# A change to a kernel

A Trainium2 kernel in raw Bass. Each change is traced through the code before it is run; then its result is given, and at the end why.

## The inputs

From the reference program:

~~~python
kernel_name = 'mk_macaron_d2_jaxref_r8_2c658b'
~~~

The reference program's inputs, by name, type and shape:

~~~text
L0_attn_x: float32 [8, 512, 128]
L0_attn_ln_gamma: float32 [128]
L0_attn_ln_beta: float32 [128]
L0_attn_in_proj_w: float32 [128, 512]
L0_attn_conv_w: float32 [256, 4]
L0_attn_conv_b: float32 [256]
L0_attn_x_proj_w: float32 [256, 40]
L0_attn_dt_proj_w: float32 [8, 256]
L0_attn_dt_proj_b: float32 [256]
L0_attn_A_log: float32 [256, 16]
L0_attn_D: float32 [256]
L0_attn_out_proj_w: float32 [256, 128]
L0_attn_glu_w: float32 [128, 256]
L0_attn_glu_b: float32 [256]
L0_ffn_W_gate: float32 [128, 8]
L0_ffn_W1: float32 [8, 128, 512]
L0_ffn_b1: float32 [8, 512]
L0_ffn_W2: float32 [8, 512, 128]
L0_ffn_b2: float32 [8, 128]
L1_attn_Wqkv: float32 [384, 128]
L1_attn_bqkv: float32 [384]
L1_attn_Wout: float32 [128, 128]
L1_attn_bout: float32 [128]
L1_ffn_w1s: float32 [128, 512]
L1_ffn_w2s: float32 [128, 512]
L1_ffn_w3s: float32 [512, 128]
L1_ffn_W1: float32 [8, 128, 512]
L1_ffn_W2: float32 [8, 128, 512]
L1_ffn_W3: float32 [8, 512, 128]
L1_ffn_Wg: float32 [128, 8]
~~~

## The kernel

This version passes the check below. Parts that the changes do not touch are left out, as marked.

~~~python
import math
from contextlib import ExitStack
import numpy as np
import concourse.bass as bass
from concourse import mybir
F32 = mybir.dt.float32
F32R = mybir.dt.float32r
ALU = mybir.AluOpType
ACT = mybir.ActivationFunctionType
AX = mybir.AxisListType
NSEQ, SEQ, D = 8, 512, 128
P = 128
NT = SEQ // P
EPS = 1e-5
E = 8
HID = 512
HC = HID // P
INNER, NST, RANK, TAPS = 256, 16, 8, 4
NH = INNER // P
# ... lines 20 to 27 left out
        self.sem, self.base, self.unit = sem, base, unit
        self.place = {name: k + 1 for k, name in enumerate(steps)}
    def at(self, rnd, step=None):
        k = self.place[step] if step is not None else 1
        return self.base + self.unit * (rnd * len(self.place) + k)
class Signals:
    def __init__(self, nc, ctx):
        self.nc, self.ctx, self.sems, self.held = nc, ctx, {}, {}
    def count(self, name, rounds=1, steps=("",), unit=1):
        if name not in self.sems:
            self.sems[name] = self.ctx.enter_context(self.nc.semaphore(name))
            self.held[name] = 0
        base = self.held[name]
        self.held[name] += unit * rounds * len(steps)
        return Count(self.sems[name], base, steps, unit)
    def dma(self, name, rounds=1, steps=("",)):
        return self.count(name, rounds, steps, 16)
def tokens(dram, g):
    return dram[g * SEQ:(g + 1) * SEQ, :].rearrange("(k p) d -> p k d", p=P)
def tokens_at(t0):
    return slice(t0 * NT, t0 * NT + NT)
def every(pieces):
    for _ in pieces:
        pass
def ln_tiles(sb, tag=""):
    return dict(stats=sb("stats" + tag, [P, NT, 6]), mv=sb("mv" + tag, [P, NT, 2]), sd=sb("sd" + tag, [P, NT]),
                rs=sb("rs" + tag, [P, NT]), nm=sb("nm" + tag, [P, NT]), tick=sb("tick" + tag, [P, 1]))
# ... lines 55 to 83 left out
        x = eng.tensor_scalar(dst[:, k, :], src[:, k, :], T["mv"][:, k, 0:1], T["rs"][:, k:k + 1], ALU.subtract, ALU.mult)
# ... lines 85 to 90 left out
    eng.matmul(out, ahi, bhi, start=True, stop=False)
    eng.matmul(out, ahi, blo, start=False, stop=False)
    return eng.matmul(out, alo, bhi, start=False, stop=True)
def consts(nc, S, sb):
    C = dict(ident=sb("ident", [P, P]), eps=sb("eps", [P, 1]), minus_half=sb("minus_half", [P, 1]), one=sb("one", [P, 1]), pow2=sb("pow2", [P, E]))
    zeroed = S.count("ident_zeroed")
    def pool(eng):
        eng.memset(C["ident"][:], 0.0).then_inc(zeroed.sem)
        eng.wait_ge(zeroed.sem, zeroed.at(0))
        eng.affine_select(out=C["ident"][:], in_=C["ident"][:], compare_op=ALU.not_equal, fill=1.0,
                          base=0, pattern=[[-1, P]], channel_multiplier=1)
# ... lines 102 to 109 left out
def ffn0_weights(a):
    return dict(up=lambda e: a["L0_ffn_W1"][e], down=lambda e: a["L0_ffn_W2"][e].rearrange("(c p) d -> p c d", p=P),
                gate=a["L0_ffn_W_gate"], b1=a["L0_ffn_b1"].rearrange("e (c p) -> (e c) p", p=P), b2=a["L0_ffn_b2"])
class Bank:
    def __init__(self, psum):
        self.psum, self.free = psum, None
    def wait(self, eng):
        if self.free is not None:
            eng.wait_ge(*self.free)
class Side:
    def __init__(self, eng, pieces, places, back=-1):
        self.eng, self.pieces, self.places, self.back, self.begun = eng, pieces, places, back, {}
    def step(self, v):
        s, j = divmod(v, E * HC)
        s -= self.back
        if 0 <= s < NSEQ:
            if s not in self.begun:
                self.begun[s] = self.pieces(self.eng, s)
# ... lines 128 to 140 stand in the diff
    W["raw_ld"] = [S.dma(f"f0_raw{r}_loaded", 2) for r in range(4)]
    W["dn_ld"] = [S.dma(f"f0_down{r}_loaded", 2) for r in range(4)]
    W["split"] = S.count("f0_weights_split", E, ("hi", "lo"))
    W["b1_T"], W["b1_at"] = S.count("f0_b1_turned"), S.count("f0_b1_ready")
    split, raw_ld = W["split"], W["raw_ld"]
    def sync_small(eng):
        eng.dma_start(W["wg"][:], w["gate"]).then_inc(W["small"].sem, 16)
        eng.dma_start(W["b1_rows"][:], w["b1"]).then_inc(W["small"].sem, 16)
        eng.dma_start(W["b2"][:], w["b2"]).then_inc(W["small"].sem, 16)
    def sync_experts(eng):
# ... lines 151 to 166 stand in the diff
    NJ, NR, LEAD = E * HC, 3, 2
    END = NSEQ * NJ
    T = ln_tiles(sb, tag)
    xn, xT = sb("xn" + tag, [P, NT, D]), sb("xT" + tag, [P, SEQ])
# ... lines 171 to 177 left out
    n = "f0" + tag
    pd = S.count(n + "_prep_dve", NSEQ, ("stats", "mv", "lo", "lg", "top", "sel", "sub", "pick", "sum", "rec", "mk"))
    pa = S.count(n + "_prep_act", NSEQ, ("out", "xT", "hi", "exp"))
    pq = S.count(n + "_prep_pool", NSEQ, ("eps", "neg", "rs", "nm"))
    pp = S.count(n + "_prep_pe", NSEQ, ("T", "gate"))
    up_done, relu, y_done = S.count(n + "_up_done", END), S.count(n + "_relu_done", END), S.count(n + "_down_done", END)
    acc_done = S.count(n + "_acc_done", NSEQ * E)
    bias_p, bias_a, bias_d = S.count(n + "_bias_pe", NSEQ, ("T", "mm")), S.count(n + "_bias_act", NSEQ), S.count(n + "_bias_dve", NSEQ)
    PREP_PE, PREP_ACT, PREP_POOL = (25, 27), (24, 25, 25, 28), (23,)
    PREP_DVE = (22, 22, 26, 27, 27, 27, 27, 29, 29, 29, 29)
    SLOTS = range(-12, END + 7)
    def prep_pool(eng, s):
        norm_scales(eng, T, C, pd.sem, pd.at(s, "mv"), pq, s, ("eps", "neg", "rs", "nm"))
        yield
    def prep_pe(eng, s):
        q = s % 2
        eng.wait_ge(pa.sem, pa.at(s, "out"))
        XB.wait(eng)
        transposes(eng, XB.psum, xn, C["ident"]).then_inc(pp.sem)
        XB.free = (pd.sem, pd.at(s, "lo"))
        yield
        eng.wait_ge(pa.sem, pa.at(s, "xT"))
        if s == 0:
            eng.wait_ge(W["small"].sem, W["small"].at(0, "b2"))
        XB.wait(eng)
        for k in range(NT):
            x = eng.matmul(XB.psum[:, k * E:(k + 1) * E], xT[:, k * P:(k + 1) * P], W["wg"][:], start=True, stop=True)
        x.then_inc(pp.sem)
        XB.free = (pd.sem, pd.at(s, "lg"))
        yield
    def prep_act(eng, s):
        q = s % 2
        if s >= 1:
            eng.wait_ge(pp.sem, pp.at(s - 1, "T"))
# ... lines 212 to 214 left out
        if s >= 1:
            eng.wait_ge(pp.sem, pp.at(s - 1, "gate"))
        eng.wait_ge(pp.sem, pp.at(s, "T"))
        eng.copy(xT[:], XB.psum[:]).then_inc(pa.sem)
        yield
        if s >= 2:
            eng.wait_ge(up_done.sem, up_done.at((s - 1) * NJ - 1))
        eng.copy(xT_hi[q][:], XB.psum[:]).then_inc(pa.sem)
# ... lines 223 to 226 left out
    def prep_dve(eng, s):
# ... lines 228 to 231 left out
        eng.wait_ge(pd.sem, pd.at(s, "stats"))
# ... lines 233 to 246 left out
        second, first = top[:, :, 1:2].to_broadcast([P, NT, E]), top[:, :, 0:1].to_broadcast([P, NT, E])
# ... lines 248 to 263 left out
        eng.scalar_tensor_tensor(mk[q][:], ex[:], 0.5 / E, den[:, :, None].to_broadcast([P, NT, E]), ALU.mult, ALU.mult).then_inc(pd.sem)
        yield
    def pe(eng):
        side = Side(eng, prep_pe, PREP_PE)
        for v in SLOTS:
            if 0 <= v < END:
# ... lines 270 to 272 left out
                if j == 0:
                    eng.wait_ge(pd.sem, pd.at(s, "lo"))
                if s == 0 and c == 0:
                    eng.wait_ge(W["split"].sem, W["split"].at(e, "lo"))
                H.wait(eng)
                three(eng, H.psum[:], W["up_hi"][:, e, h], W["up_lo"][:, e, h], xT_hi[q][:], xT_lo[q][:]).then_inc(up_done.sem)
                H.free = (relu.sem, relu.at(v))
            if LEAD <= v < END + LEAD:
# ... lines 281 to 284 left out
                if s == 0 and c == 0:
                    eng.wait_ge(W["dn_ld"][e % 4].sem, W["dn_ld"][e % 4].at(e // 4))
# ... lines 287 to 289 left out
                for k in range(NT):
                    t = slice(k * P, (k + 1) * P)
                    x = eng.matmul(Y.psum[:, t], hf[r][:, t], W["dn"][:, e, c, :], start=c == 0 and k == 0, stop=c == HC - 1 and k == NT - 1, skip_group_check=True)
                x.then_inc(y_done.sem)
                if c == HC - 1:
                    Y.free = (acc_done.sem, acc_done.at(J // HC))
            s, j = divmod(v, NJ)
            if 0 <= s < NSEQ and j == 2:
                eng.wait_ge(pd.sem, pd.at(s, "mk"))
                XB.wait(eng)
                for k in range(NT):
                    x = eng.transpose(XB.psum[0:E, k * P:(k + 1) * P], mk[s % 2][:, k, :], C["ident"][:])
                x.then_inc(bias_p.sem)
                XB.free = (bias_a.sem, bias_a.at(s))
            if 0 <= s < NSEQ and j == 4:
                XB.wait(eng)
                for k in range(NT):
                    x = eng.matmul(XB.psum[:, k * P:(k + 1) * P], mkT[:, k * P:(k + 1) * P], W["b2"][:], start=True, stop=True)
                x.then_inc(bias_p.sem)
                XB.free = (bias_d.sem, bias_d.at(s))
            side.step(v)
            yield
    def act(eng):
        side = Side(eng, prep_act, PREP_ACT)
        for v in SLOTS:
            s, j = divmod(v, NJ)
            if 0 <= v < END:
                e, c = divmod(j, HC)
                if v == 0:
                    eng.wait_ge(W["b1_at"].sem, W["b1_at"].at(0))
                if v >= NR:
                    eng.wait_ge(y_done.sem, y_done.at(v - NR))
                eng.wait_ge(up_done.sem, up_done.at(v))
                eng.activation(hf[v % NR][:], HB[hbank(v)].psum[:], ACT.Relu, bias=W["b1"][:, e, c:c + 1]).then_inc(relu.sem)
                if j == 3:
                    if s >= 1:
                        eng.wait_ge(bias_p.sem, bias_p.at(s - 1, "mm"))
                    eng.wait_ge(bias_p.sem, bias_p.at(s, "T"))
                    eng.copy(mkT[:], XB.psum[0:E, :]).then_inc(bias_a.sem)
            side.step(v)
            yield
    def dve(eng):
        side = Side(eng, prep_dve, PREP_DVE)
        for v in SLOTS:
            J = v - LEAD - late
            s, j = divmod(J, NJ)
            if 0 <= J < END:
                e, c = divmod(j, HC)
                q = s % 2
                if c == HC - 1:
# ... lines 340 to 351 left out
                if j == HC:
                    eng.wait_ge(bias_p.sem, bias_p.at(s, "mm"))
                    eng.wait_ge(acc_done.sem, acc_done.at(s * E))
                    eng.tensor_tensor(acc_at(s)[:], acc_at(s)[:], XB.psum[:].rearrange("p (k d) -> p k d", d=D), ALU.add).then_inc(bias_d.sem)
# ... lines 356 to 362 left out
    def x_read(s):
        return pa.sem, pa.at(s, "out")
    def done(s):
        return acc_done.sem, acc_done.at(s * E + E - 1)
    return dict(pe=pe, act=act, dve=dve, pool=pool, x_read=x_read, done=done, slots=SLOTS, spent=[xT[:], hf[0][:], hf[1][:], hf[2][:]])
def mamba(S, C, sb, a, x_at, x_ready, o_at, o_free, rows_dram, DH, XM):
    NJ, RP, RB, RD = NST * NH, 3, 3, 4
    END, LAG = NSEQ * NJ, 2
# ... lines 371 to 373 left out
    T = ln_tiles(sb, "_m")
    w_in, w_x = sb("w_in", [P, 2 * INNER]), sb("w_x", [P, NH, XW])
    w_dt2, w_out = sb("w_dt2", [RANK, INNER]), sb("w_out", [P, NH, D])
    w_glu, b_glu, ones = sb("w_glu", [P, 2 * D]), sb("b_glu", [1, 2 * D]), sb("ones", [1, P], F32R)
    ones_f, b_hi, b_lo = sb("ones_f", [1, P]), sb("b_hi", [1, 2 * D], F32R), sb("b_lo", [1, 2 * D], F32R)
    rows, cols = sb("rows", [8, P]), sb("cols", [P, 8])
# ... lines 380 to 386 stand in the diff
    ph = [sb(f"ph{r}", [P, SEQ]) for r in range(RP)]
    bt = [sb(f"bt{r}", [P, SEQ]) for r in range(RB)]
    ct = [sb(f"ct{r}", [P, SEQ]) for r in range(RB)]
    db = [sb(f"db{r}", [P, SEQ]) for r in range(RD)]
    y = two("y", [P, NH, SEQ])
# ... lines 392 to 404 stand in the diff
    hs_done, ph_done, ys_done = S.count("m_scan_done", END), S.count("m_ph_done", END), S.count("m_ysum_done", NSEQ * (NJ - NH))
# ... lines 406 to 415 stand in the diff
        return ap.rearrange("(h p) -> h p", p=P)
    def sync_weights(eng):
        eng.dma_start(rows[GAM:GAM + 1, :], row(a["L0_attn_ln_gamma"])).then_inc(vec_ld.sem, 16)
# ... lines 419 to 426 left out
        eng.dma_start(conv_w[:], a["L0_attn_conv_w"].rearrange("(h p) n -> p h n", p=P)).then_inc(mat_ld.sem, 16)
# ... lines 428 to 430 left out
    def spread(eng, tile, s, k, ld):
        eng.dma_start(tile[:], rows_dram[s % 2][k:k + 1, :].to_broadcast([P, SEQ])).then_inc(ld.sem, 16)
    def sync(eng):
        for v in SLOTS:
            s, j = divmod(v, NJ)
            if j == 25 and s + 1 < NSEQ:
                eng.wait_ge(pa.sem, pa.at(s + 1, "x"))
                eng.dma_start(rows_dram[(s + 1) % 2], xdb[RANK:XW, :]).then_inc(kept.sem, 16)
            N = (v + 6) // NH
            if v % NH == 0 and 0 <= N < END // NH:
                if N % NST == 0:
                    eng.wait_ge(kept.sem, kept.at(N // NST))
                if N >= RB:
                    eng.wait_ge(db_done.sem, db_done.at(NH * (N - RB) + 1))
                spread(eng, bt[N % RB], N // NST, N % NST, b_ld[N % RB])
            N = (v + 3) // NH
            if v % NH == 1 and 0 <= N < END // NH:
                if N >= RB:
                    eng.wait_ge(ph_done.sem, ph_done.at(NH * (N - RB) + 1))
                spread(eng, ct[N % RB], N // NST, NST + N % NST, c_ld[N % RB])
            yield
    def pool(eng):
# ... lines 453 to 459 stand in the diff
        eng.tensor_tensor(b_lo[:], b_glu[:], b_hi[:].bitcast(F32), ALU.subtract).then_inc(zeroed.sem)
        side, late = Side(eng, prep_pool, PREP_POOL), Side(eng, tail_pool, TAIL_POOL, 1)
        for v in SLOTS:
            if 0 <= v - LAG < END and (v - LAG) % NJ >= NH:
                ysum(eng, v - LAG)
            if 0 <= v + 3 < END:
# ... lines 466 to 469 left out
    def prep_pool(eng, s):
        q = s % 2
        eng.wait_ge(pd.sem, pd.at(s, "mv"))
        eng.tensor_scalar(both[:, 0, :], T["mv"][:, :, 1], EPS, None, ALU.add).then_inc(pq.sem)
        eng.tensor_scalar(both[:, 1, :], T["mv"][:, :, 1], 1.0 + EPS, EPS * EPS, ALU.mult, ALU.add).then_inc(pq.sem)
        eng.tensor_scalar(nm[:], T["mv"][:, None, :, 0].to_broadcast([P, 2, NT]), -1.0, None, ALU.mult).then_inc(pq.sem)
# ... lines 476 to 478 left out
        eng.tensor_scalar(one_rs[:], rs[:, 0, :], 1.0, None, ALU.add).then_inc(pq.sem)
        eng.tensor_tensor(nm[:], nm[:], rs[:], ALU.mult).then_inc(pq.sem)
        yield
        for h in range(NH):
            eng.wait_ge(pd.sem, pd.at(s, f"sp{h}"))
            eng.tensor_tensor(du[q][:, h, :], dt[q][:, h, :], u[q][:, h, :], ALU.mult).then_inc(pq.sem)
            yield
    def tail_pool(eng, s):
        q = s % 2
        for h in range(NH):
            eng.wait_ge(td.sem, td.at(s, f"yd{h}"))
            eng.tensor_tensor(y[q][:, h, :], y[q][:, h, :], sz[q][:, h, :], ALU.mult).then_inc(tq.sem)
            yield
        eng.wait_ge(td.sem, td.at(s, "go1"))
        eng.tensor_tensor(o_at(s)[:], o_at(s)[:], skip[q][:], ALU.add).then_inc(tq.sem)
        yield
    def prep_pe(eng, s):
        q = s % 2
        eng.wait_ge(pa.sem, pa.at(s, "out"))
        XM.wait(eng)
# ... lines 499 to 510 stand in the diff
        for h in range(NH):
            x = eng.matmul(XM.psum[0:XW, :], w_x[:, h, :], u[q][:, h, :], start=h == 0, stop=h == NH - 1)
        x.then_inc(pp.sem)
        XM.free = (pa.sem, pa.at(s, "x"))
        yield
        for h in range(NH):
            XM.wait(eng)
            eng.matmul(XM.psum[:], w_dt2[:, h * P:(h + 1) * P], xdb[0:RANK, :], start=True, stop=True).then_inc(pp.sem)
            XM.free = (pa.sem, pa.at(s, f"v{h}"))
            yield
    def prep_act(eng, s):
        q = s % 2
        if s >= 1:
            eng.wait_ge(pp.sem, pp.at(s - 1, "T"))
# ... lines 525 to 528 left out
        yield
        if s >= 2:
            eng.wait_ge(tq.sem, tq.at(s - 2, "fin"))
        for k in range(NT):
# ... lines 533 to 556 stand in the diff
            eng.wait_ge(kept.sem, kept.at(s - 1))
        eng.wait_ge(pp.sem, pp.at(s, "x"))
        eng.copy(xdb[:], XM.psum[0:XW, :]).then_inc(pa.sem)
        yield
        for h in range(NH):
            if s >= 2 and h == 0:
                eng.wait_ge(db_done.sem, db_done.at((s - 1) * NJ - 1))
            eng.wait_ge(pp.sem, pp.at(s, f"dt{h}"))
            eng.activation(dt[q][:, h, :], XM.psum[:], ACT.Identity, bias=cols[:, DB + h:DB + h + 1]).then_inc(pa.sem)
# ... lines 566 to 576 left out
    def prep_dve(eng, s):
        q = s % 2
        eng.wait_ge(*x_ready(s))
        bn_stats(eng, T, x_at(s)).then_inc(pd.sem)
        yield
        eng.wait_ge(pd.sem, pd.at(s, "stats"))
# ... lines 583 to 601 stand in the diff
            eng.scalar_tensor_tensor(dt[q][:, h, :], dt[q][:, h, :], 0.0, du[q][:, h, :], ALU.max, ALU.add).then_inc(pd.sem)
            yield
    def tail_pe(eng, s):
        eng.wait_ge(tq.sem, tq.at(s, "y21"))
        XM.wait(eng)
        for h in range(NH):
            x = eng.matmul(XM.psum[:], w_out[:, h, :], y[s % 2][:, h, :], start=h == 0, stop=h == NH - 1)
        x.then_inc(tp.sem)
        XM.free = (ta.sem, ta.at(s, "gT"))
        yield
        for i in range(2):
            XM.wait(eng)
            if s == 0 and i == 0:
                eng.wait_ge(zeroed.sem, zeroed.at(0, "b_lo"))
            for k in range(2):
                dst, t = XM.psum[:, k * 2 * D:(k + 1) * 2 * D], slice((2 * i + k) * P, (2 * i + k + 1) * P)
# ... lines 618 to 621 left out
            XM.free = (td.sem, td.at(s, f"go{i}"))
            yield
    G = XM.psum[:].rearrange("p (k c) -> p k c", k=2)
    def tail_act(eng, s):
# ... lines 626 to 628 left out
        eng.activation(gT[:], XM.psum[:], ACT.Gelu).then_inc(ta.sem)
        yield
        for i in range(2):
# ... lines 632 to 634 left out
            eng.activation(sg[:, 2 * i:2 * i + 2, :], G[:, :, D:2 * D], ACT.Sigmoid).then_inc(ta.sem)
# ... lines 636 to 651 left out
            eng.wait_ge(pd.sem, pd.at(s, "sp1"))
# ... lines 653 to 691 left out
    def pe(eng):
        side, late = Side(eng, prep_pe, PREP_PE), Side(eng, tail_pe, TAIL_PE, 1)
        for v in SLOTS:
            if v == -NJ:
                eng.wait_ge(vec_ld.sem, vec_ld.at(4))
                eng.transpose(XM.psum[:, 0:8], rows[0:8, :], C["ident"][0:8, 0:8]).then_inc(rows_T.sem)
                XM.free = (ready.sem, ready.at(0, "cols"))
# ... lines 699 to 712 left out
    def dve(eng):
        side, late = Side(eng, prep_dve, PREP_DVE), Side(eng, tail_dve, TAIL_DVE, 1)
        for v in SLOTS:
            if v == -NJ:
                eng.wait_ge(rows_T.sem, rows_T.at(0))
                eng.tensor_copy(cols[:], XM.psum[:, 0:8]).then_inc(ready.sem)
                eng.wait_ge(a_exp.sem, a_exp.at(0))
                eng.tensor_scalar(a_neg[:], a_neg[:], -1.0, None, ALU.mult).then_inc(ready.sem)
            if 0 <= v < END:
                scan(eng, v)
            if 0 <= v < END:
# ... lines 724 to 727 left out
    def x_read(s):
        return pa.sem, pa.at(s, "skip")
    def done(s):
        return tq.sem, tq.at(s, "fin")
    return dict(pe=pe, act=act, dve=dve, sync=sync, pool=pool, sync_weights=sync_weights, x_read=x_read, done=done)
def front(nc, S, C, bank, lasting, xin, a, f0, K, w1):
# ... lines 734 to 739 stand in the diff
        def sb_scan(name, shape, dt=F32):
# ... lines 741 to 788 stand in the diff
                for u in range(NU):
                    k = NU * i + u
                    if k >= 4:
                        eng.wait_ge(split.sem, split.at(k - 4, "lo"))
                    eng.dma_start(A["spent"][k % 4], w1["up"][u](e)).then_inc(raw_ld[k % 4].sem, 16)
                eng.dma_start(K["dn"][:, e, :, :], w1["down"](e)).then_inc(K["dn_ld"].sem, 16)
            eng.wait_ge(K["dn_ld"].sem, K["dn_ld"].at(E + 1))
        def split_experts(eng):
# ... lines 797 to 803 stand in the diff
                    k, hi, lo = NU * i + u, K["up_hi"][u][:, e, :], K["up_lo"][u][:, e, :]
                    eng.wait_ge(raw_ld[k % 4].sem, raw_ld[k % 4].at(k // 4))
                    eng.tensor_copy(hi, A["spent"][k % 4]).then_inc(split.sem)
                    eng.wait_ge(split.sem, split.at(k, "hi"))
                    eng.tensor_tensor(lo, A["spent"][k % 4], hi.bitcast(F32), ALU.subtract).then_inc(split.sem)
        def norms_dve(eng):
            for s in range(NSEQ - 1):
                eng.wait_ge(*F["done"](s))
                norms.mean(eng, s)
                yield
                yield
                norms.scale(eng, s)
                yield
                yield
                yield
        def norms_act(eng):
            for s in range(NSEQ - 1):
                yield
                norms.root(eng, s)
# ... lines 823 to 838 stand in the diff
            block.scalar(act)
            block.vector(dve)
            block.tensor(pe)
def attention(nc, S, C, bank, K, a):
# ... lines 843 to 847 left out
    NU = NSEQ * GU
    GD = HG * HD
# ... lines 850 to 852 left out
    with ExitStack() as ctx:
        def sb(name, shape, dt=F32):
            return ctx.enter_context(nc.sbuf_tensor(name + "_a", shape, dt))
# ... lines 856 to 860 left out
        T = ln_tiles(sb)
# ... lines 862 to 873 left out
        ones, b_vo = o1[0][0:1, 0:P // GD, :].rearrange("p b c -> p (b c)"), o1[1][0:1, :, :].rearrange("p b c -> p (b c)")
# ... lines 875 to 878 left out
        zeroed = S.count("a_zeroed", 1, ("ones", "qd0", "kT", "vb", "qd1", "qd2"))
# ... lines 880 to 883 left out
        pp = S.count("a_prep_pe", NSEQ, ("T", "q", "k", "v"))
        pa = S.count("a_prep_act", NSEQ, ("xT", "q", "k"))
        pd = S.count("a_prep_dve", NSEQ, ("q", "k", "v"))
# ... lines 887 to 907 left out
        def sync(eng):
            eng.dma_start(b_rows[:], a["L1_attn_bqkv"][0:2 * D].rearrange("(k p) -> k p", k=2)).then_inc(small.sem, 16)
            eng.dma_start(b_vo[:, 0:D], a["L1_attn_bqkv"][2 * D:3 * D].rearrange("(o n) -> o n", o=1)).then_inc(mats.sem, 16)
            eng.dma_start(b_vo[:, D:2 * D], a["L1_attn_bout"].rearrange("(o n) -> o n", o=1)).then_inc(mats.sem, 16)
            for k, wx in enumerate((w_q, w_k, w_v)):
                eng.dma_start(wx[:], wT[:, k * D:(k + 1) * D]).then_inc(mats.sem, 16)
            eng.dma_start(w_o[:], a["L1_attn_Wout"]).then_inc(mats.sem, 16)
            for s in range(NSEQ):
                eng.wait_ge(pd.sem, pd.at(s, "q"))
                for copy in range(4):
                    eng.dma_start(q_rows[s, :, copy, :, :], (q_hi, q_lo)[copy % 2][:].bitcast(F32)).then_inc(q_out.sem, 16)
                eng.wait_ge(pd.sem, pd.at(s, "k"))
                for copy in range(4):
                    eng.dma_start(k_rows[s, :, copy, :, :], (k_hi, k_lo)[copy // 2][:].bitcast(F32)).then_inc(k_out.sem, 16)
                eng.wait_ge(q_out.sem, q_out.at(s, "last"))
                eng.wait_ge(k_out.sem, k_out.at(s, "last"))
                strips(eng, s, 0)
                strips(eng, s, 1)
                eng.wait_ge(pd.sem, pd.at(s, "v"))
                eng.dma_start(tokens(v_rows, s), v_tok[:]).then_inc(v_out.sem, 16)
                eng.wait_ge(v_out.sem, v_out.at(s))
                if s <= 1:
                    eng.wait_ge(zeroed.sem, zeroed.at(0, "vb"))
                else:
                    eng.wait_ge(pv_done.sem, pv_done.at(2 * (GU * (s - 1)) - 1))
                v, low, mid, high = vb[s % 2], slice(0, PAD), slice(PAD, PAD + QB), slice(PAD + QB, KW)
                rows = v_rows[s * SEQ:(s + 1) * SEQ, :].rearrange("(b i) d -> i b d", i=QB)
                eng.dma_start(v[low, 1:NB, :], rows[:, 0:NB - 1, :]).then_inc(v_in[s % 2].sem, 16)
                eng.dma_start(v[mid, 0:NB, :], rows).then_inc(v_in[s % 2].sem, 16)
                eng.dma_start(v[high, 0:NB - 1, :], rows[:, 1:NB, :]).then_inc(v_in[s % 2].sem, 16)
                strips(eng, s, 2)
                strips(eng, s, 3)
# ... lines 940 to 943 left out
        def less_max(eng, u):
            X, M = sc[u % 4], mx[u % 4]
# ... lines 946 to 954 left out
            eng.wait_ge(ln_d.sem, ln_d.at(s, "mv"))
# ... lines 956 to 1009 left out
        def prep_pe(eng, s, name):
            X = BANK[name]
# ... lines 1012 to 1033 left out
        def prep_act(eng, s, name):
            X = BANK[name]
            if name == "T":
                eng.wait_ge(pp.sem, pp.at(s, "T"))
# ... lines 1038 to 1048 left out
        def prep_dve(eng, s, name):
            X = BANK[name]
            if name in ("q", "k"):
                hi, lo, col, stored = (q_hi, q_lo, 0, q_out) if name == "q" else (k_hi, k_lo, 1, k_out)
# ... lines 1053 to 1080 left out
            eng.wait_ge(ln_d.sem, ln_d.at(s, "stats"))
# ... lines 1082 to 1180 left out
            eng.wait_ge(zeroed.sem, zeroed.at(0, "ones"))
# ... lines 1182 to 1283 left out
TILES = NSEQ * NT
TOK = NSEQ * SEQ
NU = 2
# ... lines 1287 to 1290 left out
    return dict(up=[pick("L1_ffn_w1s", "L1_ffn_W1"), pick("L1_ffn_w2s", "L1_ffn_W2")],
                down=lambda e: pick("L1_ffn_w3s", "L1_ffn_W3")(e).rearrange("(c p) d -> p c d", p=P), gate=a["L1_ffn_Wg"])
class Norms:
    def __init__(self, S, C, K, at_once):
        self.x, self.C, self.T, self.at_once = K["x"], C, K["norm"], at_once
# ... lines 1296 to 1298 left out
        T, d = self.T, self.d
# ... lines 1300 to 1302 left out
        eng.wait_ge(d.sem, d.at(s, "stats"))
        bn_mean(eng, T).then_inc(d.sem)
    def root(self, eng, s):
        eng.wait_ge(self.d.sem, self.d.at(s, "mv"))
# ... lines 1307 to 1313 left out
        T, d, t = self.T, self.d, tokens_at(s)
# ... lines 1315 to 1319 left out
def ffn1_kept(nc, S, C, sb):
    K = dict(x=sb("x_all", [P, TILES, D]),
             wg=sb("k_wg", [P, E]), tri=sb("k_tri", [P, P], F32R), one_r=sb("k_one_r", [P, P], F32R), one_f=sb("k_one_f", [P, E]),
             steps128=sb("k_steps128", [P, TILES]), tile_no=sb("k_tile_no", [P, RT]), cap=sb("k_cap", [P, E]), ids=sb("k_ids", [P, TILES]),
             part=sb("k_part", [P, 2]), last=sb("k_last", [P, 1]))
# ... lines 1325 to 1331 left out
        K["up_hi"] = [sb(f"k_up_hi{u}", [P, E + 1, HID], F32R) for u in range(NU)]
        K["up_lo"] = [sb(f"k_up_lo{u}", [P, E + 1, HID], F32R) for u in range(NU)]
    def numbers(eng, out, step, base, across):
        eng.iota(out, [[step, out.shape[1]]], base=base, channel_multiplier=across, allow_small_or_imprecise_dtypes=True).then_inc(made.sem)
# ... lines 1336 to 1339 left out
        eng.affine_select(out=tri_f[:], in_=tri_f[:], compare_op=ALU.is_gt, fill=0.0, base=0, pattern=[[1, P]], channel_multiplier=-1).then_inc(made.sem)
# ... lines 1341 to 1344 left out
        eng.tensor_copy(K["one_r"][:], K["one_f"][:, 0:1].to_broadcast([P, P])).then_inc(made.sem)
# ... lines 1346 to 1353 left out
def ffn1(nc, S, C, bank, K, M, tag, xout):
    NE, R, U = 6, 4, 4
    EJ, AJ = NE * HC, NSEQ * HC
    xn_tok, yr, lists = M["xn_tok"], M["yr"], M["lists"]
    with ExitStack() as ctx:
        def sb(name, shape, dt=F32):
            return ctx.enter_context(nc.sbuf_tensor(name + tag, shape, dt))
        def ring(n, name, shape, dt=F32):
            return [sb(name + str(p), shape, dt) for p in range(n)]
        first, dn, x_all = xout is None, K["dn"], K["x"]
# ... lines 1364 to 1368 left out
        mx, v1, slot_f = (sb(n, [P, NT]) for n in ("mx", "v1", "slot_f"))
        ohr, run = sb("ohr", [P, NT, E], F32R), ring(2, "run", [P, E])
        slot = sb("slot", [P, TILES], U32)
# ... lines 1372 to 1375 left out
        gel, hf, hT = ring(2, "gel", [P, HID]), ring(4, "hf", [P, HID]), ring(2, "hT", [P, HID])
# ... lines 1377 to 1379 left out
        up_hi, up_lo = K["up_hi"], K["up_lo"]
        B = [Bank(b) for b in bank]
        HB, HT, XB, YB = B[0:4], B[4:6], B[6], B[7]
        spare_st = S.dma("f1_lists_cleared")
        pa = S.count("f1_prep_act", NSEQ, ("xn", "xT", "hi"))
        x_T, x_lod = S.count("f1_prep_turned", NSEQ), S.count("f1_prep_lo", NSEQ)
        pp = S.count("f1_prep_pe", NSEQ, ("gate", "rank"))
        pd = S.count("f1_prep_dve", NSEQ, ("lg", "max", "ge", "wt", "v1", "st", "o0", "oh", "ohr", "row", "own", "sum", "run", "slot"))
# ... lines 1388 to 1403 left out
        if first:
            zero, tri_f = sb("zero", [P, D]), sb("tri_f", [P, P])
            zeroed, zero_st = S.count("f1_zeroed"), S.dma("f1_spare_rows_zeroed")
        else:
            spared = S.count("f1_spare_ready")
        def sync(eng):
            if first:
                eng.wait_ge(zeroed.sem, zeroed.at(0))
                eng.dma_start(xn_tok[TOK:TOK + P, :], zero[:]).then_inc(zero_st.sem, 16)
                eng.wait_ge(K["made"].sem, K["made"].at(0, "spare"))
            else:
                eng.wait_ge(spared.sem, spared.at(0))
            eng.dma_start(lists[:, :].rearrange("(c j l) o -> j c (l o)", l=P, j=P), spare[:]).then_inc(spare_st.sem, 16)
            for s in range(NSEQ):
                eng.wait_ge(pa.sem, pa.at(s, "xn"))
                eng.dma_start(tokens(xn_tok, s), xn[s % 4][:]).then_inc(xn_st[s % 4].sem, 16)
            eng.wait_ge(listed.sem, listed.at(TILES - 1))
            eng.dma_start(rows[:], lists[:, :].rearrange("(c j l) o -> j c (l o)", l=P, j=P)).then_inc(rows_ld.sem, 16)
            for r in range(R):
                eng.wait_ge(yb_st[r].sem, yb_st[r].at(RT // R - 1))
            stored = 0
            for i, s in enumerate(FINAL):
                if i >= 4:
                    eng.wait_ge(added.sem, added.at(i - 4))
                eng.dma_start(yl[i % 4][:], tokens(yr, s)).then_inc(yl_ld[i % 4].sem, 16)
                if i >= 4 and not first:
                    store(eng, i - 4)
            if not first:
                for i in range(NSEQ - 4, NSEQ):
                    store(eng, i)
                for s in range(NE, NSEQ):
                    eng.wait_ge(sacc.sem, sacc.at(s))
                    eng.dma_start(tokens(xout, s), x_all[:, tokens_at(s), :]).then_inc(out_st.sem, 16)
                eng.wait_ge(out_st.sem, out_st.at(NSEQ - 1))
# ... lines 1438 to 1451 left out
                eng.wait_ge(pd.sem, pd.at(s, "slot"))
# ... lines 1453 to 1474 left out
        def prep_steps(eng, pieces, places):
            live = {}
# ... lines 1477 to 1535 left out
                eng.wait_ge(pd.sem, pd.at(s - 1, "slot"))
# ... lines 1537 to 1547 left out
            eng.wait_ge(pd.sem, pd.at(s, "v1"))
# ... lines 1549 to 1604 left out
        def shared_sum(eng, J):
            s, c = divmod(J, HC)
            if c == HC - 1:
                X = x_all[:, tokens_at(s), :]
# ... lines 1609 to 1625 left out
        def experts_of(eng, h):
            _, r = nc.values_load_multi_w_load_instructions(te[0:1, h:h + U], engines=(mybir.EngineType.PE,), min_val=0, max_val=E - 1)
            return zip(range(h, h + U), r)
        def pe(eng):
# ... lines 1630 to 1644 left out
            for h in range(RT + 2):
                if h < RT:
# ... lines 1647 to 1650 left out
                    for u in range(NU):
                        hi, lo = (t[u][:, bass.ds(e, 1), :].rearrange("p a n -> p (a n)") for t in (up_hi, up_lo))
# ... lines 1653 to 1723 left out
            eng.wait_ge(pd.sem, pd.at(NSEQ - 1, "slot"))
# ... lines 1725 to 1747 left out
                eng.tensor_scalar(sel[:, c, :], js[:], K["part"][:, c:c + 1], None, ALU.is_equal).then_inc(rt.sem)
# ... lines 1749 to 1806 left out
def program(nc, a, out):
    with ExitStack() as ctx:
        S = Signals(nc, ctx)
        def sb(name, shape, dt=F32):
            return ctx.enter_context(nc.sbuf_tensor(name, shape, dt))
        C = consts(nc, S, sb)
        bank = [ctx.enter_context(nc.psum_tensor(f"bank{b}", [P, SEQ], F32)) for b in range(8)]
        M = dict(xn_tok=nc.dram_tensor("xn_tok", [TOK + P, D], F32, kind="Internal").ap(),
                 yr=nc.dram_tensor("yr", [TOK + E * TOK, D], F32, kind="Internal").ap(),
                 lists=nc.dram_tensor("lists", [E * TOK, 1], F32, kind="Internal").ap())
        f0, f1 = ffn0_weights(a), ffn1_weights(a)
        K = ffn1_kept(nc, S, C, sb)
# ... lines 1819 to 1840 left out
~~~

## The check

Each version is built for the chip and then run in the instruction-level simulator with its race detector on. The run must end, and the outputs must be finite and agree with the reference within bounds. A version can fail by a data race, a semaphore race, a deadlock, NaN or inf, wrong values, a read of memory that it has not written, or a refusal by the build. The simulator fills memory that was never written with NaN and refuses most reads of bytes that still belong to an earlier tile.

## Change 1, to the kernel above

~~~diff
--- before.py
+++ after.py
@@ -128,13 +128,14 @@
             for _ in range(self.places.count(j)):
                 next(self.begun[s], None)
 def weave(*parts):
-    slot, live = min(first for first, _ in parts), list(parts)
+    slot, live = min(part[0] for part in parts), list(parts)
     while live:
         for part in list(live):
-            if slot >= part[0] and next(part[1], "end") == "end":
+            steps = part[2](slot) if len(part) > 2 else 1
+            if slot >= part[0] and any(next(part[1], "end") == "end" for _ in range(steps)):
                 live.remove(part)
         slot += 1
-def ffn0_up(nc, S, sb, w, raw):
+def ffn0_up(nc, S, sb, w):
     W = dict(up_hi=sb("up_hi", [P, E, HID], F32R), up_lo=sb("up_lo", [P, E, HID], F32R), dn=sb("dn", [P, E, HC, D]), wg=sb("wg", [P, E]),
              b1=sb("b1", [P, E, HC]), b1_rows=sb("b1_rows", [E * HC, P]), b2=sb("b2", [E, D]))
     W["small"] = S.dma("f0_small_loaded", 1, ("wg", "b1", "b2"))
@@ -151,16 +152,16 @@
         for e in range(E):
             if e >= 4:
                 eng.wait_ge(split.sem, split.at(e - 4, "lo"))
-            eng.dma_start(raw[e % 4][:], w["up"](e)).then_inc(raw_ld[e % 4].sem, 16)
+            eng.dma_start(W["raw"][e % 4], w["up"](e)).then_inc(raw_ld[e % 4].sem, 16)
             if e >= 4:
                 eng.wait_ge(W["dn_ld"][e % 4].sem, W["dn_ld"][e % 4].at(e // 4 - 1))
             eng.dma_start(W["dn"][:, e, :, :], w["down"](e)).then_inc(W["dn_ld"][e % 4].sem, 16)
     def pool(eng):
         for e in range(E):
             eng.wait_ge(raw_ld[e % 4].sem, raw_ld[e % 4].at(e // 4))
-            eng.tensor_copy(W["up_hi"][:, e, :], raw[e % 4][:]).then_inc(split.sem)
+            eng.tensor_copy(W["up_hi"][:, e, :], W["raw"][e % 4]).then_inc(split.sem)
             eng.wait_ge(split.sem, split.at(e, "hi"))
-            eng.tensor_tensor(W["up_lo"][:, e, :], raw[e % 4][:], W["up_hi"][:, e, :].bitcast(F32), ALU.subtract).then_inc(split.sem)
+            eng.tensor_tensor(W["up_lo"][:, e, :], W["raw"][e % 4], W["up_hi"][:, e, :].bitcast(F32), ALU.subtract).then_inc(split.sem)
     W.update(sync_small=sync_small, sync_experts=sync_experts, pool=pool)
     return W
 def ffn0(S, C, sb, W, tag, x_at, x_ready, acc_at, acc_ready, hbank, ybank, HB, YB, XB, late=0):
@@ -380,7 +381,7 @@
     a_neg, conv_w = sb("a_neg", [P, NH, NST]), sb("conv_w", [P, NH, TAPS])
     xm, skip = sb("xm_m", [P, NT, D]), two("skip", [P, NT, D])
     both, rs, nm, one_rs = sb("both_m", [P, 2, NT]), sb("rs2_m", [P, 2, NT]), sb("nm2_m", [P, 2, NT]), sb("one_rs_m", [P, NT])
-    hT, xi = sb("hT", [P, SEQ]), sb("xi", [P, NH, TAPS - 1 + SEQ])
+    hT = sb("hT", [P, SEQ])
     u, sz = two("u", [P, NH, SEQ]), two("sz", [P, NH, SEQ])
     xdb = sb("xdb", [XW, SEQ])
     dt, du = two("dt", [P, NH, SEQ]), two("du", [P, NH, SEQ])
@@ -392,13 +393,13 @@
     gT, sg = sb("gT", [P, SEQ]), sb("sg", [P, NT, D])
     GAM, BET, CB, DV, DB = 0, 1, 2, 4, 6
     vec_ld, mat_ld = S.dma("m_vectors_loaded", 5), S.dma("m_weights_loaded", 8)
-    zeroed = S.count("m_zeroed", 1, ("ones", "one_r", "xi", "b_hi", "b_lo"))
+    zeroed = S.count("m_zeroed", 1, ("ones", "one_r", "b_hi", "b_lo"))
     rows_T, a_exp = S.count("m_rows_turned"), S.count("m_a_exp")
     ready = S.count("m_consts_ready", 1, ("cols", "a"))
-    pd = S.count("m_prep_dve", NSEQ, ("stats", "mv", "h", "c00", "c10", "c01", "c11", "c02", "c12", "c03", "c13", "sp0", "sp1"))
+    pd = S.count("m_prep_dve", NSEQ, ("stats", "mv", "h", "c03", "c02", "c01", "c00", "c13", "c12", "c11", "c10", "sp0", "sp1"))
     pq = S.count("m_prep_pool", NSEQ, ("eps", "eps2", "neg", "rs", "one", "nm", "du0", "du1"))
-    pa = S.count("m_prep_act", NSEQ, ("out", "skip", "e0", "e1", "e2", "e3", "u0", "u1", "x", "v0", "a0", "x0", "v1", "a1", "x1", "l0", "l1"))
-    pp = S.count("m_prep_pe", NSEQ, ("T", "in0", "in1", "in2", "in3", "x", "dt0", "dt1"))
+    pa = S.count("m_prep_act", NSEQ, ("out", "skip", "e2", "e3", "u0", "u1", "x", "v0", "a0", "x0", "v1", "a1", "x1", "l0", "l1"))
+    pp = S.count("m_prep_pe", NSEQ, ("T", "in2", "in3", "in0", "in1", "x", "dt0", "dt1"))
     kept = S.dma("m_rows_kept", NSEQ)
     b_ld, c_ld = [S.dma(f"m_b{r}_spread", END) for r in range(RB)], [S.dma(f"m_c{r}_spread", END) for r in range(RB)]
     da_done, db_done = S.count("m_decay_done", END), S.count("m_db_done", END)
@@ -406,10 +407,10 @@
     td = S.count("m_tail_dve", NSEQ, ("yd0", "yd1", "go0", "go1"))
     tq = S.count("m_tail_pool", NSEQ, ("y20", "y21", "fin"))
     tp, ta = S.count("m_tail_pe", NSEQ, ("op", "gl0", "gl1")), S.count("m_tail_act", NSEQ, ("gT", "sg0", "sg1"))
-    PREP_PE = (14, 16, 17, 18, 19, 24, 26, 27)
-    PREP_ACT = (13, 15, 16, 17, 18, 19, 22, 22, 24, 26, 26, 26, 27, 27, 27, 27, 27)
-    PREP_DVE = (9, 9, 15, 18, 18, 19, 19, 20, 20, 21, 21, 28, 28)
-    PREP_POOL = (11, 28, 28)
+    PREP_PE = (13, 15, 16, 17, 20, 24, 26, 27)
+    PREP_ACT = (12, 14, 15, 16, 23, 23, 24, 26, 26, 26, 27, 27, 27, 27, 27)
+    PREP_DVE = (9, 9, 14, 18, 18, 19, 19, 21, 21, 22, 22, 28, 28)
+    PREP_POOL = (10, 28, 28)
     TAIL_PE, TAIL_ACT, TAIL_DVE, TAIL_POOL = (3, 4, 6), (3, 4, 6), (1, 1, 5, 7), (2, 2, 8)
     SLOTS = range(-NJ, END + 10)
     def row(ap):
@@ -453,7 +454,6 @@
         eng.memset(ones_f[:], 1.0).then_inc(zeroed.sem)
         eng.wait_ge(zeroed.sem, zeroed.at(0, "ones"))
         eng.tensor_copy(ones[:], ones_f[:]).then_inc(zeroed.sem)
-        eng.memset(xi[:, :, 0:TAPS - 1], 0.0).then_inc(zeroed.sem)
         eng.wait_ge(mat_ld.sem, mat_ld.at(7))
         eng.tensor_copy(b_hi[:], b_glu[:]).then_inc(zeroed.sem)
         eng.wait_ge(zeroed.sem, zeroed.at(0, "b_hi"))
@@ -499,12 +499,12 @@
         transposes(eng, XM.psum, xm, C["ident"]).then_inc(pp.sem)
         XM.free = (pd.sem, pd.at(s, "h"))
         yield
-        for c in range(4):
-            if c == 0 and s == 0:
+        for c in (2, 3, 0, 1):
+            if c == 2 and s == 0:
                 eng.wait_ge(mat_ld.sem, mat_ld.at(7))
             XM.wait(eng)
             eng.matmul(XM.psum[:], w_in[:, c * P:(c + 1) * P], hT[:], start=True, stop=True).then_inc(pp.sem)
-            XM.free = (pa.sem, pa.at(s, f"e{c}"))
+            XM.free = (pa.sem, pa.at(s, f"e{c}")) if c >= NH else (pd.sem, pd.at(s, f"c{c}0"))
             yield
         eng.wait_ge(pa.sem, pa.at(s, "u1"))
         XM.wait(eng)
@@ -533,24 +533,16 @@
             x = eng.activation(skip[q][:, k, :], x_at(s)[:, k, :], ACT.Identity, bias=nm[:, 0, k:k + 1], scale=one_rs[:, k:k + 1])
         x.then_inc(pa.sem)
         yield
-        for c in range(4):
-            if c == 0:
-                if s == 0:
-                    eng.wait_ge(zeroed.sem, zeroed.at(0, "xi"))
-                else:
-                    eng.wait_ge(pd.sem, pd.at(s - 1, "c13"))
-            if c == 2 and s >= 2:
+        for h in range(NH):
+            if h == 0 and s >= 2:
                 eng.wait_ge(tq.sem, tq.at(s - 2, "y21"))
-            eng.wait_ge(pp.sem, pp.at(s, f"in{c}"))
-            if c < NH:
-                eng.copy(xi[:, c, TAPS - 1:], XM.psum[:]).then_inc(pa.sem)
-            else:
-                eng.activation(sz[q][:, c - NH, :], XM.psum[:], ACT.Silu).then_inc(pa.sem)
+            eng.wait_ge(pp.sem, pp.at(s, f"in{NH + h}"))
+            eng.activation(sz[q][:, h, :], XM.psum[:], ACT.Silu).then_inc(pa.sem)
             yield
         for h in range(NH):
             if s == 0 and h == 0:
                 eng.wait_ge(ready.sem, ready.at(0, "cols"))
-            eng.wait_ge(pd.sem, pd.at(s, f"c{h}3"))
+            eng.wait_ge(pd.sem, pd.at(s, f"c{h}0"))
             eng.activation(u[q][:, h, :], u[q][:, h, :], ACT.Silu, bias=cols[:, CB + h:CB + h + 1]).then_inc(pa.sem)
             yield
         if s >= 1:
@@ -583,19 +575,19 @@
         bn_mean(eng, T).then_inc(pd.sem)
         yield
         if s >= 1:
-            eng.wait_ge(pp.sem, pp.at(s - 1, "in3"))
+            eng.wait_ge(pp.sem, pp.at(s - 1, "in1"))
         eng.wait_ge(pp.sem, pp.at(s, "T"))
         eng.tensor_scalar(hT[:], XM.psum[:], cols[:, GAM:GAM + 1], cols[:, BET:BET + 1], ALU.mult, ALU.add).then_inc(pd.sem)
         yield
-        for k in range(TAPS):
-            for h in range(NH):
-                x, cv = xi[:, h, k:k + SEQ], u[q][:, h, :]
-                if k == 0:
-                    eng.wait_ge(pa.sem, pa.at(s, f"e{h}"))
-                    eng.tensor_scalar(cv, x, conv_w[:, h, k:k + 1], None, ALU.mult).then_inc(pd.sem)
+        for h in range(NH):
+            for k in reversed(range(TAPS)):
+                back, cv = TAPS - 1 - k, u[q][:, h, :]
+                if back == 0:
+                    eng.wait_ge(pp.sem, pp.at(s, f"in{h}"))
+                    eng.tensor_scalar(cv, XM.psum[:], conv_w[:, h, k:k + 1], None, ALU.mult).then_inc(pd.sem)
                 else:
-                    eng.wait_ge(pd.sem, pd.at(s, f"c{h}{k - 1}"))
-                    eng.scalar_tensor_tensor(cv, x, conv_w[:, h, k:k + 1], cv, ALU.mult, ALU.add).then_inc(pd.sem)
+                    eng.wait_ge(pd.sem, pd.at(s, f"c{h}{k + 1}"))
+                    eng.scalar_tensor_tensor(cv[:, back:], XM.psum[:, 0:SEQ - back], conv_w[:, h, k:k + 1], cv[:, back:], ALU.mult, ALU.add).then_inc(pd.sem)
                 yield
         for h in range(NH):
             eng.wait_ge(pa.sem, pa.at(s, f"l{h}"))
@@ -734,6 +726,10 @@
     NJ, LM, LB = E * HC, 56, 110
     END = NSEQ * NJ
     LN, norms = LB + END - 40, K["norms"][0]
+    def pace(slot):
+        if slot < LM:
+            return 1
+        return 1 + (slot % 3 != 0) if slot < LB else int(slot % 3 != 0)
     with ExitStack() as ctx, ExitStack() as scan_ctx:
         def sb(name, shape, dt=F32):
             return ctx.enter_context(nc.sbuf_tensor(name, shape, dt))
@@ -741,48 +737,41 @@
             return scan_ctx.enter_context(nc.sbuf_tensor(name, shape, dt))
         B = [Bank(b) for b in bank]
         HB, YB, DH, XB, XM = B[0:2], B[2:4], bank[4:6], B[6], B[7]
-        raw = [K["x"][:, tokens_at(r), :].rearrange("p k d -> p (k d)") for r in range(4)]
-        xp, acc = K["x"][:, tokens_at(5), :], [K["x"][:, tokens_at(s), :] for s in (6, 7)]
         rows_dram = [nc.dram_tensor(f"bc_rows{p}", [2 * NST, SEQ], F32, kind="Internal").ap() for p in range(2)]
-        x_ld, acc_ld = S.dma("f0_x_loaded", NSEQ), S.dma("f0_acc_loaded", NSEQ)
-        def o_at(s):
+        x_ld = [S.dma(f"f0_x{p}_loaded", NSEQ // 2) for p in range(2)]
+        def x_of(s):
             return K["x"][:, tokens_at(s), :]
-        def o_free(s):
-            if s < 5:
-                return W["split"].sem, W["split"].at(E - 1, "lo")
-            return A["x_read"](NSEQ - 1) if s == 5 else M["x_read"](s)
+        def loaded(s):
+            return x_ld[s % 2].sem, x_ld[s % 2].at(s // 2)
+        slots_of_first = [slot for slot in range(-12, 2 * END) for _ in range(pace(slot))]
+        def slot_of_first(v):
+            return slots_of_first[v + 12]
         def first(k, until):
-            return k % 2 if until <= LB else 0
+            return k % 2 if slot_of_first(until) <= LB else 0
         def second(k, since):
-            return k % 2 if since >= END + 2 else 1
-        M = mamba(S, C, sb_scan, a, lambda s: acc[s % 2], lambda s: A["done"](s), o_at, o_free, rows_dram, DH, XM)
+            return k % 2 if since >= slot_of_first(END + 2) else 1
+        M = mamba(S, C, sb_scan, a, x_of, lambda s: A["done"](s), x_of, lambda s: M["x_read"](s), rows_dram, DH, XM)
         scan_end = nc.sbuf_base
         scan_ctx.close()
         K["weights"](lasting)
         sb("scan_rest", [P, (scan_end - nc.sbuf_base) // 4])
-        W = ffn0_up(nc, S, sb, f0, raw)
-        A = ffn0(S, C, sb, W, "a", lambda s: xp, lambda s: (x_ld.sem, x_ld.at(s)), lambda s: acc[s % 2], lambda s: (acc_ld.sem, acc_ld.at(s)),
-                 lambda J: first(J, J + 1), lambda G: first(G, 4 * G + 6), HB, YB, XB)
-        F = ffn0(S, C, sb, W, "b", o_at, M["done"], o_at, M["done"],
-                 lambda J: second(J, LB + J), lambda G: second(G, LB + 4 * G), HB, YB, XB)
+        W = ffn0_up(nc, S, sb, f0)
+        A = ffn0(S, C, sb, W, "a", x_of, loaded, x_of, loaded, lambda J: first(J, J + 1), lambda G: first(G, 4 * G + 6), HB, YB, XB)
+        F = ffn0(S, C, sb, W, "b", x_of, M["done"], x_of, M["done"], lambda J: second(J, LB + J), lambda G: second(G, LB + 4 * G), HB, YB, XB)
+        W["raw"] = F["spent"]
         raw_ld, split = [S.dma(f"k_raw{r}_loaded", (E + 1) * NU // 2) for r in range(4)], K["split"]
-        def sync_a(eng):
-            eng.dma_start(xp[:], tokens(xin, 0)).then_inc(x_ld.sem, 16)
+        def load(eng, s):
+            if s >= 2:
+                eng.wait_ge(*loaded(s - 2))
+            eng.dma_start(x_of(s), tokens(xin, s)).then_inc(x_ld[s % 2].sem, 16)
+        def sync(eng):
+            load(eng, 0)
             W["sync_small"](eng)
             W["sync_experts"](eng)
             M["sync_weights"](eng)
-            for v in A["slots"]:
-                s, j = divmod(v, NJ)
-                if j == 0 and s < NSEQ:
-                    if s >= 2:
-                        eng.wait_ge(*M["x_read"](s - 2))
-                    eng.dma_start(acc[s % 2][:], tokens(xin, s)).then_inc(acc_ld.sem, 16)
-                if j == 26 and s + 2 < NSEQ:
-                    eng.wait_ge(*A["x_read"](s + 1))
-                    eng.dma_start(xp[:], tokens(xin, s + 2)).then_inc(x_ld.sem, 16)
-                yield
-        def sync(eng):
-            weave((-12, sync_a(eng)), (LM - NJ, M["sync"](eng)))
+            for s in range(1, NSEQ):
+                load(eng, s)
+            weave((LM - NJ, M["sync"](eng)))
             eng.wait_ge(*M["done"](NSEQ - 1))
             eng.dma_start(K["wg"][:], w1["gate"]).then_inc(K["dn_ld"].sem, 16)
             for i, e in enumerate([E] + list(range(E))):
@@ -797,7 +786,7 @@
             W["pool"](eng)
             yield
         def pool(eng):
-            weave((-12, A["pool"](eng)), (0, split_experts(eng)), (LM - NJ, M["pool"](eng)), (LB - 12, F["pool"](eng)))
+            weave((-12, A["pool"](eng), pace), (0, split_experts(eng)), (LM - NJ, M["pool"](eng)), (LB - 12, F["pool"](eng)))
             eng.wait_ge(*M["done"](NSEQ - 1))
             for i, e in enumerate([E] + list(range(E))):
                 for u in range(NU):
@@ -823,16 +812,16 @@
                 for _ in range(4):
                     yield
         def act(eng):
-            weave((-12, A["act"](eng)), (LM - NJ, M["act"](eng)), (LB - 12, F["act"](eng)), (LN, norms_act(eng)))
+            weave((-12, A["act"](eng), pace), (LM - NJ, M["act"](eng)), (LB - 12, F["act"](eng)), (LN, norms_act(eng)))
         def dve(eng):
             eng.wait_ge(W["b1_T"].sem, W["b1_T"].at(0))
             eng.tensor_copy(W["b1"][:].rearrange("p e c -> p (e c)"), XB.psum[:, 0:E * HC]).then_inc(W["b1_at"].sem)
-            weave((-12, A["dve"](eng)), (LM - NJ, M["dve"](eng)), (LB - 12, F["dve"](eng)), (LN, norms_dve(eng)))
+            weave((-12, A["dve"](eng), pace), (LM - NJ, M["dve"](eng)), (LB - 12, F["dve"](eng)), (LN, norms_dve(eng)))
         def pe(eng):
             eng.wait_ge(W["small"].sem, W["small"].at(0, "b2"))
             eng.transpose(XB.psum[:, 0:E * HC], W["b1_rows"][:], C["ident"][0:E * HC, 0:E * HC]).then_inc(W["b1_T"].sem)
             XB.free = (W["b1_at"].sem, W["b1_at"].at(0))
-            weave((-12, A["pe"](eng)), (LM - NJ, M["pe"](eng)), (LB - 12, F["pe"](eng)))
+            weave((-12, A["pe"](eng), pace), (LM - NJ, M["pe"](eng)), (LB - 12, F["pe"](eng)))
         with nc.Block() as block:
             block.sync(sync)
             block.gpsimd(pool)
~~~

### Trace

1. Hunks in order.
 - `weave`: takes an optional third part entry that gives steps per slot.
 - `ffn0_up`: drops `raw` and reads `W["raw"]`.
 - `mamba` tiles: `xi` goes.
 - `mamba` counts: `m_zeroed` loses "xi", the `pd`/`pa`/`pp` names are reordered or shortened, and all four `PREP_*` tuples change.
 - Pool: the memset of `xi` goes.
 - `prep_pe`: input matmuls run in order 2, 3, 0, 1, and banks for 0 and 1 are freed by DVE `c00`, `c10`.
 - `prep_act`: copies e0, e1 go, and u waits on `c{h}0`.
 - `prep_dve`: the convolution reads `XM.psum` directly.
 - `front`: adds `pace`, moves x, acc and output into `x_of(s)`, splits `x_ld` in two, adds `slot_of_first`, sets `W["raw"] = F["spent"]`, rewrites sync, and gives `pace` to A on pool, act, dve and pe.

2. Counts against places. `pa` has 15 names and `PREP_ACT` 15 places. `pp` has 8 and 8. `pd` has 13 and 13. `pq` increments are untouched. The DVE loop issues c03, c02, c01, c00, c13, ..., c10, the declared order, and each step waits on `c{h}{k + 1}`, its predecessor. `m_zeroed` now has four names and four increments (ones_f, ones, b_hi, b_lo). All agree.

3. Convolution values and legality. For k=3, back=0, and cv = x·w3. For k=0, back=3, and `cv[:, 3:] += XM.psum[:, 0:509]·w0`. This is the causal four-tap sum with zero padding. Each `scalar_tensor_tensor` has one PSUM tensor input and one SBUF input, which is within the Trainium skill's VectorE limit of one PSUM tensor input (the PSUM page). `conv_w` is loaded before use: in0 follows in2 on PE, and in2 waits `mat_ld.at(7)`.

4. Can PE overwrite XM while DVE still reads it? in1 does `XM.wait`, which is `c00`, the last of the four reads of in0. The x matmul waits on `c10` and `u1`. in0 waits on `e3`, so ACT has finished the bank. Places: in0 17, c03..c00 18 to 19, in1 20, c13..c10 21 to 22, u0/u1 23, x 24. Tail uses 3, 4, 6 on PE and ACT, and 5, 7 on DVE. No crossing within this bank.

5. WAR on hT: DVE waits `pp.at(s - 1, "in1")`, now the last reader. WAR on u[q]: in0 of s follows e3 of s, which follows `tq` y21 of s-2, after the pool's du of s-2 and the DVE yd of s-2. Ordered.

6. `raw = F["spent"]`: four [P, 512] tiles of F. The pool finishes `split_experts` in its own stream before it issues M's "fin" of sequence 0, and F's chain starts at `M["done"](0)`. F's writes to them come after that.

7. x in place: A's accumulator is now the loaded x itself. The first accumulate needs y_done, which descends from `pa` "out", the read of x. M's output goes to the same tile after `x_read(s)`, "skip". Loads use alternate semaphores and wait for the load two earlier, so no two in flight share a count.

8. `weave` mechanics. `next` returns None on a yield, so `any` continues. A with pace 2 advances two v per slot, and with pace 0 none. M has no third entry, so it advances one v per slot, from slot LM - NJ = 24 at v = -32. Hence M's v sits at slot v + 56.

9. A's position. Slots -12..55 have pace 1, so v = slot and v = 55 after slot 55. Slots 56..109 are 54 slots, 18 of them multiples of 3: 18·1 + 36·2 = 90 steps, so v = 145 after slot 109. From slot 110 on, only non-multiples of 3 step A: two in three. A is 36 ahead at slot 109 and loses one every three slots, so the lead is used up near slot 217.

10. What does M on DVE require of A? `prep_dve` begins with `eng.wait_ge(*x_ready(s))`, which is `A["done"](s)`, i.e. `acc_done.at(s * E + E - 1)`. With `Side` back=-1 and first place 9, sequence s is at M v = 32(s-1) + 9, slot 32s + 33. A's DVE handles J = v - 2 (LEAD 2, late 0). The last J of s is 32s + 31, which is at A v = 32s + 33. So A must have reached v ≥ slot at that slot. Formerly v = slot, and A precedes M in the `weave` list: just enough.

11. Trips by hand.
 - s=0: slot 33, A v=33, issued first in the same slot. Good.
 - s=1: slot 65. Slots 56..65 give 3·1 + 7·2 = 17, v=72 ≥ 65. Good.
 - s=5: slot 193. Slots 110..193 are 84, 28 multiples, 56 steps, v=201 ≥ 193. Good.
 - s=6: slot 225. Slots 110..225 are 116, 39 multiples (111..225), 77 steps, v=222. Needed: 225. Slot 225 itself has pace 0.
 - s=7: slot 257. 148 slots, 49 multiples, 99 steps, v=244. Needed: 257.

12. Does another engine supply `acc_done`? The increment is in unprinted lines, but the accumulation sits in `dve` under `if c == HC - 1:`. PE frees Y on `acc_done`, printed ACT and PE code never increments it, and GPSIMD cannot read PSUM. M's `side.step` on DVE is likewise in unprinted lines; place 9 falls exactly on A's finish under the old one-to-one slots, which agrees with it being called with v. So in the DVE stream the wait for A done(6) precedes the DVE instruction that raises it, three A steps later. VectorE's queue is strict FIFO, so it never moves on.

13. Can something else fail first? `first`/`second` map bank use through `slots_of_first`, which matches `weave`'s pace. `slot_of_first(END + 2)` stays inside the list. SBUF use shrinks with `xi` gone. No earlier race was found in the printed lines.

14. Weighing: the convolution rewrite closes on printed waits, in-place x on waits that are partly in left-out lines. The pacing does not: at slot 225 DVE should block on its own later A accumulate for sequence 6, on every schedule. The forecast is a hang, met after about five sequences of otherwise ordered work.

Verdict before the run: it deadlocks (chance of passing: 5 in 100).

### Result

The version deadlocked.

~~~text
DeadlockException: Deadlock detected!
simulate(): machine quiescent with 43 timeline(s) still parked — deadlock:
  core 0 I-10879: parked on SemWait { wait: SyncWait { sync_type: semaphore, id: 156, ant_name: Some("f0a_bias_act"), wait_mode: sem_ge_imm, wait_value: Some(6), wait_reg: None }, receive_overhead_ns: 29 }
  core 0 I-1342: parked on SemWait { wait: SyncWait { sync_type: semaphore, id: 128, ant_name: Some("m_scan_done"), wait_mode: sem_ge_imm, wait_value: Some(82), wait_reg: None }, receive_overhead_ns: 8 }
  core 0 I-317: parked on SemWait { wait: SyncWait { sync_type: semaphore, id: 129, ant_name: Some("m_ph_done"), wait_mode: sem_ge_imm, wait_value: Some(82), wait_reg: None }, receive_overhead_ns: 0 }
  core 0 I-3544: parked on SemWait { wait: SyncWait { sync_type: semaphore, i
~~~

## Trying a fix

The message, which is cut, shows a wait for `f0a_bias_act` 6, which is `bias_a.at(5)`, and for scan 81 (slot 137): earlier than step 11's slot 225. A and F share `XB`. Under `pace`, A's v=162 falls in slot 134, where PE fills `XB`. In slot 135 F's v=25 makes PE run `XB.wait` on that copy, and ACT wait for F's "T". ACT's copy is A's v=163, slot 136, behind that wait: a cycle. DVE then likely stops at F's "lo", slot 136, before scan 81. The old distance, 110 slots (14 modulo 32), kept the `XB` uses apart; `int(slot % 3 != 0)` lets it drift, and causes step 11's hang too. A repair must settle A's lead at a multiple of `NJ` before F's first `XB` use, slot 103, then hold it.

~~~diff
--- before.py
+++ after.py
@@ -728,7 +728,5 @@
     LN, norms = LB + END - 40, K["norms"][0]
     def pace(slot):
-        if slot < LM:
-            return 1
-        return 1 + (slot % 3 != 0) if slot < LB else int(slot % 3 != 0)
+        return 1 + (LM <= slot < LM + 3 * NJ // 2 and slot % 3 != 0)
     with ExitStack() as ctx, ExitStack() as scan_ctx:
         def sb(name, shape, dt=F32):
~~~

Slots 56 to 103 hold 16 multiples of 3, so A gains exactly 32 steps and keeps them. From slot 103 on, A stands 142 ahead of F, again 14 modulo 32, so the `XB` uses interleave as before. A's lead over M never falls below its old value, which closes the hang at slot 225 too. `slots_of_first` follows the new pace. What remains is a race or wrong value in later sequences that the hang hid, or in left-out lines. Chance of passing: 83 in 100.

The patched version passed the check.

The run confirms that the patched version ends with right values in the simulator; it was not run on a chip. The patch cures the fault: A's lead settles before the shared `XB` uses begin. It gives up part of the change, A's slower pace beside F. That it also closes "the hang at slot 225" rests on arithmetic and left-out lines; no run showed that hang. The try's "likely" about DVE is a guess too. Its "A repair must settle A's lead at a multiple of `NJ`" is too strong: for this cycle, any repair that keeps each release of `XB` clear of the waits that need it would do. A multiple of `NJ` is the choice that restores the old spacing modulo 32.

## Why change 1 failed

The rule is the code's: each engine takes its instructions in order, and a semaphore wait holds back everything behind it on that engine. So for a bank that two interleaved streams share, the release must not stand behind a wait that needs that release, directly or through another engine. Before the change, A's and F's one-to-one stepping, at a constant distance, kept their `XB` windows apart. A chip would hang too (not run).

The trace in hindsight. The outcome was right, but by a later fault than the one met. Steps 9 to 12 saw that `pace` breaks the one-to-one slots, yet tested only `A["done"]`.

Step 13, "Can something else fail first?", never followed `XB` between A and F, though every wait of this cycle is printed.

Step 2's "each step waits on `c{h}{k + 1}`" is false for c03 and c13, which wait on PE's `in0` and `in1`; the failure does not turn on it.

Step 14 is right that the pacing hangs, but false in where: "at slot 225 DVE should block"; the cycle closes in slot 135. "met after about five sequences" fits only A, which is in its sequence 5; M, whose wait was forecast to block, is then at v=79, in its sequence 2.

The starvation arithmetic recounts correctly (222 against 225, 244 against 257). It rests on unprinted `side.step` and `acc_done` lines, and no run shows it. In the patched version A has v=257 at slot 225 and v=258 at slot 226, after which only its last few steps remain, so it lacks that fault.

To carry over. When one of several interleaved instruction streams gets its own pace, check on each engine that no wait stands ahead of an instruction on which it depends, directly or through other engines. Check this for every bank the streams share and for every result that one stream takes from another.
